# Selective-scan loop on the tensor engine: order of the B/C broadcasts and the y accumulation within each step

A Trainium2 kernel in raw Bass, reviewed for correctness before it was run.

## The reference

~~~python
import numpy as np
import jax
import jax.numpy as jnp
def _softmax(x, axis=-1):
    return jax.nn.softmax(x, axis=axis)
def _gelu(x):
    return jax.nn.gelu(x, approximate=True)
def _silu(x):
    return jax.nn.silu(x)
def _sigmoid(x):
    return jax.nn.sigmoid(x)
def _layernorm(x, axis=-1, eps=1e-05):
    m = jnp.mean(x, axis=axis, keepdims=True)
    v = jnp.var(x, axis=axis, keepdims=True)
    return (x - m) / jnp.sqrt(v + eps)
def _scatter_add(tgt, idx, src, axis=0):
    return tgt.at[idx].add(src)
def _segment_sum(src, seg, n):
    return jax.ops.segment_sum(src, seg, n)
kernel_name = 'mk_metaformer_d2_conv_nchw512_r4_996d38'
def setup_inputs(seed: int=0):
    np.random.seed(seed)
    _w = jnp.asarray
    def _rec_inputs():
        import jax
        import jax.numpy as jnp
        _gk = jax.random.key(seed)
        x = -0.0002928 + 1 * jax.random.normal(jax.random.fold_in(_gk, 1), (2, 128, 16, 16), jnp.float32)
        return x
    x = _rec_inputs()
    def _L0_conv_setup():
        import jax, jax.numpy as jnp
        import numpy as np
        DIM, D_STATE, EXPAND, D_CONV = (128, 16, 2, 4)
        D_INNER = EXPAND * DIM
        DT_RANK = (DIM + 15) // 16
        EPS = 1e-05
        def _clamp(x):
            return jnp.clip(x, -10.0, 10.0)
        def _layernorm(x, w, b):
            mu = x.mean(-1, keepdims=True)
            var = x.var(-1, keepdims=True)
            return (x - mu) * jax.lax.rsqrt(var + EPS) * w + b
        key = jax.random.key(seed)
        ks = jax.random.split(key, 8)
        B, H, W = (2, 16, 16)
        def rn(k, shape, s=0.02):
            return jax.random.normal(k, shape, jnp.float32) * s
        return {'x': jax.random.normal(ks[0], (B, DIM, H, W), jnp.float32), 'norm_w': jnp.ones((DIM,), jnp.float32), 'norm_b': jnp.zeros((DIM,), jnp.float32), 'in_proj_w': rn(ks[1], (2 * D_INNER, DIM)), 'conv_w': rn(ks[2], (D_INNER, 1, D_CONV), 0.1), 'conv_b': jnp.zeros((D_INNER,), jnp.float32), 'x_proj_w': rn(ks[3], (DT_RANK + 2 * D_STATE, D_INNER)), 'dt_proj_w': rn(ks[4], (D_INNER, DT_RANK), 0.1), 'dt_proj_b': jnp.log(jnp.expm1(jnp.full((D_INNER,), 0.01, jnp.float32))), 'A_log': jnp.log(jnp.broadcast_to(jnp.arange(1, D_STATE + 1, dtype=jnp.float32), (D_INNER, D_STATE))), 'D': jnp.ones((D_INNER,), jnp.float32), 'out_proj_w': rn(ks[5], (DIM, D_INNER))}
    _L0_conv_all = _L0_conv_setup()
    _L0_conv_in = {k: v for k, v in _L0_conv_all.items() if k in ('norm_w', 'norm_b', 'in_proj_w', 'conv_w', 'conv_b', 'x_proj_w', 'dt_proj_w', 'dt_proj_b', 'A_log', 'D', 'out_proj_w')}
    del _L0_conv_all
    def _L0_ffn_setup():
        import jax, jax.numpy as jnp
        import numpy as np
        NUM_EXPERTS = 8
        TOP_K = 2
        LN_EPS = 1e-05
        def _layernorm(x, g, b):
            mu = jnp.mean(x, axis=-1, keepdims=True)
            var = jnp.mean(jnp.square(x - mu), axis=-1, keepdims=True)
            return (x - mu) * jax.lax.rsqrt(var + LN_EPS) * g + b
        key = jax.random.key(seed)
        ks = jax.random.split(key, 8)
        B, S, D, F, E = (8, 1024, 128, 512, NUM_EXPERTS)
        return {'x': jax.random.normal(ks[0], (B, S, D), dtype=jnp.float32), 'gate_w': jax.random.normal(ks[1], (D, E), dtype=jnp.float32) * 0.02, 'w1': jax.random.normal(ks[2], (E, D, F), dtype=jnp.float32) * 0.02, 'b1': jnp.zeros((E, F), dtype=jnp.float32), 'w2': jax.random.normal(ks[3], (E, F, D), dtype=jnp.float32) * 0.02, 'b2': jnp.zeros((E, D), dtype=jnp.float32), 'ln_g': jnp.ones((D,), dtype=jnp.float32), 'ln_b': jnp.zeros((D,), dtype=jnp.float32)}
    _L0_ffn_all = _L0_ffn_setup()
    _L0_ffn_in = {k: v for k, v in _L0_ffn_all.items() if k in ('gate_w', 'w1', 'b1', 'w2', 'b2', 'ln_g', 'ln_b')}
    del _L0_ffn_all
    def _L1_conv_setup():
        import jax, jax.numpy as jnp
        import numpy as np
        EPS = 1e-06
        key = jax.random.key(seed)
        k1, k2 = jax.random.split(key)
        b, seq, d = (4, 128, 16)
        x = jax.random.normal(k1, (b, seq, d, d), dtype=jnp.float32)
        A = jax.random.uniform(k2, (d,), dtype=jnp.float32)
        return {'x': x, 'A': A}
    _L1_conv_all = _L1_conv_setup()
    _L1_conv_in = {k: v for k, v in _L1_conv_all.items() if k in ('A',)}
    del _L1_conv_all
    def _L1_ffn_setup():
        import jax, jax.numpy as jnp
        import numpy as np
        K = 2
        key = jax.random.key(seed)
        k1, k2, k3, k4 = jax.random.split(key, 4)
        B, L, D, H, E = (8, 256, 128, 256, 16)
        x = jax.random.normal(k1, (B, L, D), dtype=jnp.float32)
        W_gate = jax.random.normal(k2, (D, E), dtype=jnp.float32) * 0.02
        W1 = jax.random.normal(k3, (E, D, H), dtype=jnp.float32) * 0.02
        W2 = jax.random.normal(k4, (E, H, D), dtype=jnp.float32) * 0.02
        return {'x': x, 'W_gate': W_gate, 'W1': W1, 'W2': W2}
    _L1_ffn_all = _L1_ffn_setup()
    _L1_ffn_in = {k: v for k, v in _L1_ffn_all.items() if k in ('W_gate', 'W1', 'W2')}
    del _L1_ffn_all
    return {'x': x, 'L0_conv_norm_w': _L0_conv_in['norm_w'], 'L0_conv_norm_b': _L0_conv_in['norm_b'], 'L0_conv_in_proj_w': _L0_conv_in['in_proj_w'], 'L0_conv_conv_w': _L0_conv_in['conv_w'], 'L0_conv_conv_b': _L0_conv_in['conv_b'], 'L0_conv_x_proj_w': _L0_conv_in['x_proj_w'], 'L0_conv_dt_proj_w': _L0_conv_in['dt_proj_w'], 'L0_conv_dt_proj_b': _L0_conv_in['dt_proj_b'], 'L0_conv_A_log': _L0_conv_in['A_log'], 'L0_conv_D': _L0_conv_in['D'], 'L0_conv_out_proj_w': _L0_conv_in['out_proj_w'], 'L0_ffn_gate_w': _L0_ffn_in['gate_w'], 'L0_ffn_w1': _L0_ffn_in['w1'], 'L0_ffn_b1': _L0_ffn_in['b1'], 'L0_ffn_w2': _L0_ffn_in['w2'], 'L0_ffn_b2': _L0_ffn_in['b2'], 'L0_ffn_ln_g': _L0_ffn_in['ln_g'], 'L0_ffn_ln_b': _L0_ffn_in['ln_b'], 'L1_conv_A': _L1_conv_in['A'], 'L1_ffn_W_gate': _L1_ffn_in['W_gate'], 'L1_ffn_W1': _L1_ffn_in['W1'], 'L1_ffn_W2': _L1_ffn_in['W2']}
def reference(x, L0_conv_norm_w, L0_conv_norm_b, L0_conv_in_proj_w, L0_conv_conv_w, L0_conv_conv_b, L0_conv_x_proj_w, L0_conv_dt_proj_w, L0_conv_dt_proj_b, L0_conv_A_log, L0_conv_D, L0_conv_out_proj_w, L0_ffn_gate_w, L0_ffn_w1, L0_ffn_b1, L0_ffn_w2, L0_ffn_b2, L0_ffn_ln_g, L0_ffn_ln_b, L1_conv_A, L1_ffn_W_gate, L1_ffn_W1, L1_ffn_W2):
    import jax
    import jax.numpy as jnp
    def _L0_conv_ref(x, norm_w, norm_b, in_proj_w, conv_w, conv_b, x_proj_w, dt_proj_w, dt_proj_b, A_log, D, out_proj_w):
        import jax, jax.numpy as jnp
        import numpy as np
        DIM, D_STATE, EXPAND, D_CONV = (128, 16, 2, 4)
        D_INNER = EXPAND * DIM
        DT_RANK = (DIM + 15) // 16
        EPS = 1e-05
        def _clamp(x):
            return jnp.clip(x, -10.0, 10.0)
        def _layernorm(x, w, b):
            mu = x.mean(-1, keepdims=True)
            var = x.var(-1, keepdims=True)
            return (x - mu) * jax.lax.rsqrt(var + EPS) * w + b
        B, C, H, W = x.shape
        L = H * W
        x = _clamp(x)
        xs = x.reshape(B, C, L).transpose(0, 2, 1)
        xs = _clamp(_layernorm(xs, norm_w, norm_b))
        xz = xs @ in_proj_w.T
        xin, z = jnp.split(xz, 2, axis=-1)
        xc = jax.lax.conv_general_dilated(xin.transpose(0, 2, 1), conv_w, (1,), [(D_CONV - 1, 0)], feature_group_count=D_INNER)
        xc = jax.nn.silu(xc + conv_b[None, :, None]).transpose(0, 2, 1)
        xdbl = xc @ x_proj_w.T
        dt = xdbl[..., :DT_RANK]
        Bm = xdbl[..., DT_RANK:DT_RANK + D_STATE]
        Cm = xdbl[..., DT_RANK + D_STATE:]
        dt = jax.nn.softplus(dt @ dt_proj_w.T + dt_proj_b)
        A = -jnp.exp(A_log)
        def step(h, inp):
            dt_t, B_t, C_t, x_t = inp
            dA = jnp.exp(dt_t[..., None] * A)
            h = dA * h + (dt_t * x_t)[..., None] * B_t[:, None, :]
            y = jnp.einsum('bdn,bn->bd', h, C_t)
            return (h, y)
        scan_xs = (dt.transpose(1, 0, 2), Bm.transpose(1, 0, 2), Cm.transpose(1, 0, 2), xc.transpose(1, 0, 2))
        h0 = jnp.zeros((B, D_INNER, D_STATE), xc.dtype)
        _, ys = jax.lax.scan(step, h0, scan_xs)
        y = ys.transpose(1, 0, 2) + xc * D
        y = y * jax.nn.silu(z)
        out = y @ out_proj_w.T
        out = _clamp(out)
        out = _layernorm(out, jnp.ones((C,), out.dtype), jnp.zeros((C,), out.dtype))
        out = out.transpose(0, 2, 1).reshape(B, C, H, W)
        return _clamp(out)
    def _L0_ffn_ref(x, gate_w, w1, b1, w2, b2, ln_g, ln_b):
        import jax, jax.numpy as jnp
        import numpy as np
        NUM_EXPERTS = 8
        TOP_K = 2
        LN_EPS = 1e-05
        def _layernorm(x, g, b):
            mu = jnp.mean(x, axis=-1, keepdims=True)
            var = jnp.mean(jnp.square(x - mu), axis=-1, keepdims=True)
            return (x - mu) * jax.lax.rsqrt(var + LN_EPS) * g + b
        B, S, D = x.shape
        E = gate_w.shape[1]
        x_norm = _layernorm(x, ln_g, ln_b)
        xf = x_norm.reshape(B * S, D)
        logits = xf @ gate_w
        probs = jax.nn.softmax(logits, axis=-1)
        dispatch_w, expert_idx = jax.lax.top_k(probs, TOP_K)
        combine = jnp.sum(jax.nn.one_hot(expert_idx, E, dtype=xf.dtype) * dispatch_w[..., None], axis=1)
        out = jnp.zeros_like(xf)
        for e in range(E):
            h = jax.nn.gelu(xf @ w1[e] + b1[e], approximate=False)
            y = h @ w2[e] + b2[e]
            out = out + combine[:, e:e + 1] * y
        return x + out.reshape(B, S, D)
    def _L1_conv_ref(x, A):
        import jax, jax.numpy as jnp
        import numpy as np
        EPS = 1e-06
        b, seq, d, _ = x.shape
        log_A = jnp.log(jnp.clip(A, EPS))
        cs_A = jnp.cumsum(jnp.broadcast_to(log_A, (seq, d)), axis=0)
        log_M = cs_A[:, None, :] - cs_A[None, :, :]
        idx = jnp.arange(seq)
        mask = idx[:, None] >= idx[None, :]
        M = jnp.where(mask[:, :, None], jnp.exp(log_M), 0.0)
        out = jnp.einsum('tjr,bjrc->btrc', M, x)
        return out
    def _L1_ffn_ref(x, W_gate, W1, W2):
        import jax, jax.numpy as jnp
        import numpy as np
        K = 2
        B, L, D = x.shape
        E = W_gate.shape[1]
        xf = x.reshape(-1, D)
        T = xf.shape[0]
        probs = jax.nn.softmax(xf @ W_gate, axis=-1)
        top_g, top_i = jax.lax.top_k(probs, K)
        gates = jnp.zeros((T, E), dtype=x.dtype).at[jnp.arange(T)[:, None], top_i].set(top_g)
        def step(y, params):
            W1e, W2e, ge = params
            h = jax.nn.gelu(xf @ W1e, approximate=False)
            return (y + ge[:, None] * (h @ W2e), None)
        y0 = jnp.zeros((T, D), dtype=x.dtype)
        y, _ = jax.lax.scan(step, y0, (W1, W2, gates.T))
        return y.reshape(B, L, D)
    def _gn(v, G=32, eps=1e-05):
        B_, C_, H_, W_ = v.shape
        g = v.reshape(B_, G, C_ // G, H_, W_)
        m = jnp.mean(g, axis=(2, 3, 4), keepdims=True)
        s = jnp.var(g, axis=(2, 3, 4), keepdims=True)
        return ((g - m) / jnp.sqrt(s + eps)).reshape(v.shape)
    def _ln_c(v, eps=1e-06):
        m = jnp.mean(v, axis=1, keepdims=True)
        s = jnp.var(v, axis=1, keepdims=True)
        return (v - m) / jnp.sqrt(s + eps)
    def _ln_t(v, eps=1e-05):
        m = jnp.mean(v, axis=-1, keepdims=True)
        s = jnp.var(v, axis=-1, keepdims=True)
        return (v - m) / jnp.sqrt(s + eps)
    def _to_tokens(v):
        B_, C_, H_, W_ = v.shape
        return v.reshape(B_, C_, H_ * W_).transpose(0, 2, 1)
    def _from_tokens(t, like):
        B_, C_, H_, W_ = like.shape
        return t.transpose(0, 2, 1).reshape(B_, C_, H_, W_)
    x = x + _L0_conv_ref(_ln_c(x), L0_conv_norm_w, L0_conv_norm_b, L0_conv_in_proj_w, L0_conv_conv_w, L0_conv_conv_b, L0_conv_x_proj_w, L0_conv_dt_proj_w, L0_conv_dt_proj_b, L0_conv_A_log, L0_conv_D, L0_conv_out_proj_w)
    t = _to_tokens(x)
    t = t + _L0_ffn_ref(_ln_t(t), L0_ffn_gate_w, L0_ffn_w1, L0_ffn_b1, L0_ffn_w2, L0_ffn_b2, L0_ffn_ln_g, L0_ffn_ln_b)
    x = _from_tokens(t, x)
    x = x + _L1_conv_ref(_ln_c(x), L1_conv_A)
    t = _to_tokens(x)
    t = t + _L1_ffn_ref(_ln_t(t), L1_ffn_W_gate, L1_ffn_W1, L1_ffn_W2)
    x = _from_tokens(t, x)
    return x
_drawn_inputs = setup_inputs
def setup_inputs(seed=0):
    import zlib
    import numpy as np
    out = dict(_drawn_inputs(seed))
    spreads = {'L0_conv_norm_w': (1.0, 0.2),
     'L0_conv_norm_b': (0.0, 0.1),
     'L0_conv_conv_b': (0.0, 0.1),
     'L0_conv_dt_proj_b': (-4.600166320800781, 0.6),
     'L0_conv_D': (1.0, 0.2),
     'L0_ffn_b1': (0.0, 0.8),
     'L0_ffn_b2': (0.0, 0.758),
     'L0_ffn_ln_g': (1.0, 0.6),
     'L0_ffn_ln_b': (0.0, 0.8)}
    factors = {'L0_conv_x_proj_w': 29.346,
     'L0_conv_dt_proj_w': 111.204,
     'L0_conv_A_log': 8.0,
     'L0_ffn_gate_w': 5.174,
     'L0_ffn_w1': 8.0,
     'L0_ffn_w2': 8.0,
     'L1_ffn_W_gate': 8.0,
     'L1_ffn_W1': 8.0,
     'L1_ffn_W2': 8.0}
    for name, (base, spread) in spreads.items():
        noise = np.random.default_rng([zlib.crc32(name.encode()), seed]).standard_normal(out[name].shape)
        drawn = base * np.exp(spread * noise) if base else spread * noise
        out[name] = jnp.asarray(drawn.astype(out[name].dtype))
    for name, factor in factors.items():
        out[name] = (out[name] * factor).astype(out[name].dtype)
    return out
~~~

## The kernel before

This version passed the check below.

Parts that the change does not touch are left out, as marked.

~~~python
from contextlib import ExitStack
import numpy as np
import concourse.bass as bass
from concourse import mybir
F32 = mybir.dt.float32
F32R = mybir.dt.float32r
BF16 = mybir.dt.bfloat16
ALU = mybir.AluOpType
ACT = mybir.ActivationFunctionType
AX = mybir.AxisListType
NB = 2
C = 128
H = 16
T = 256
TT = T // 128
DI = 256
DC = DI // 128
NS = 16
TAPS = 4
DTR = 8
BC = 2 * NS
SPLIT = 3
XP = SPLIT * BC + DTR
DT0 = SPLIT * BC
EXPERTS = (8, 16)
UNITS = 16
UW = 256
UC = UW // 128
TOPK = 2
CLAMP = 10.0
RING = 2
ACC = TT * UNITS
COLS = {}
# ... lines 34 to 39 left out
PACKED = _at
SEMS = """
# ... lines 42 to 54 left out
def bass_metaformer(nc, x, packed, dt_rows, conv_w, w1_0, w2_0, b2, decay, w1_1, w2_1, out):
    with ExitStack() as ctx:
        def sb(name, shape, dt=F32):
            return ctx.enter_context(nc.sbuf_tensor(name, shape, dt))
# ... lines 59 to 140 left out
        b_ps = [ctx.enter_context(nc.psum_tensor(f"b_ps_{p}", [128, 2, T], F32)) for p in range(RING)]
        y_ps = ctx.enter_context(nc.psum_tensor("y_ps", [128, DC, T], F32))
        m_ps = ctx.enter_context(nc.psum_tensor("m_ps", [128, 512], F32))
        h_ps = [ctx.enter_context(nc.psum_tensor(f"h_ps_{p}", [128, UC, T], F32)) for p in range(RING)]
        o_ps = [ctx.enter_context(nc.psum_tensor(f"o_ps_{p}", [128, 2, T], F32)) for p in range(RING)]
# ... lines 146 to 153 left out
        s = {name: ctx.enter_context(nc.semaphore(name)) for name in SEMS}
# ... lines 155 to 437 left out
                nc.vector.tensor_scalar(dt_w[b][:], dt_e[b][:], 1.0, None, ALU.add).then_inc(s["onep_dt"], 1)
                dve.wait_ge(s["onep_dt"], b + 1)
                link(nc.vector.scalar_tensor_tensor(dt_e[b][:], dt_w[b][:], -1.0, dt_e[b][:], ALU.add, ALU.subtract))
                dve.wait_ge(s["ln_dt"], b + 1)
                link(nc.vector.tensor_tensor(dt_l[b][:], dt_l[b][:], dt_e[b][:], ALU.subtract))
                nc.vector.scalar_tensor_tensor(dt[b][:], dt_ps[b][:], 0.0, dt_l[b][:], ALU.max, ALU.add).then_inc(s["dt_ready"], 1)
                dve.wait_ge(s["dt_ready"], b + 1)
                link(nc.vector.tensor_tensor(dtx[b][:], dt[b][:], xc[b][:], ALU.mult))
            def scan(b):
                def input_n(n, p):
                    m = n + NS * b
                    dve.wait_ge(s["bc_ready"], m + 1)
                    nc.vector.tensor_tensor(dbx[p][:], dtx[b][:], bc_ps[p][0].rearrange("p (o t) -> p o t", o=1).to_broadcast([128, DC, T]),
                                            ALU.mult).then_inc(s["dbx_done"], 1)
                def scan_n(n, p):
                    m = n + NS * b
                    dve.wait_ge(s["dbx_done"], m + 1 + RING)
                    dve.wait_ge(s["da_done"], m + 1)
                    dve.wait_ge(s["hc_done"], m + 1)
                    nc.vector.tensor_tensor_scan(hs[p][:].rearrange("p c t -> p (c t)"),
                                                 da[p][:].rearrange("p c t -> p (c t)"),
                                                 dbx[p][:].rearrange("p c t -> p (c t)"),
                                                 0.0, ALU.mult, ALU.add).then_inc(s["h_done"], 1)
                input_n(0, 0)
                with dve.Fori(0, NS // RING - 1) as i:
                    for p in range(RING):
                        input_n(i * RING + (p + 1), 1 - p)
                        scan_n(i * RING + p, p)
                input_n(NS - 1, 1)
                scan_n(NS - 2, 0)
                scan_n(NS - 1, 1)
            def gate_out(b):
                dve.wait_ge(s["y_done"], NS * (b + 1) + RING)
                nc.vector.tensor_tensor(yz[b][:], y_ps[:], sz[b][:], ALU.mult).then_inc(s["yz_ready"], 1)
            def norm_out(b):
                dve.wait_ge(s["o_ps"], b + 1)
                link(clamp(norm_a[b][:], m_tok))
                statistics(b, norm_a[b], 1e-5, "var3")
                link(normalise(b, norm_b[b], norm_a[b], rstd[b], "rstd3", b))
                link(clamp(norm_b[b][:], norm_b[b][:]))
                link(nc.vector.tensor_tensor(t_tok[b][:], x_tok[b][:], norm_b[b][:], ALU.add))
                statistics(b, t_tok[b], 1e-5, "var4")
                link(normalise(b, xn_tok[b], t_tok[b], rstd[b], "rstd4", b))
                link(nc.vector.tensor_tensor(veps[b][:], rstd[b][:], rstd[b][:], ALU.mult))
                link(nc.vector.tensor_tensor(veps[b][:], veps[b][:], mv[b][:, :, 1], ALU.mult))
                nc.vector.tensor_scalar(veps[b][:], veps[b][:], 1e-5, None, ALU.add).then_inc(s["var5"], 1)
                link(nc.vector.tensor_tensor(t_tok[b][:], t_tok[b][:], xn_tok[b][:], ALU.add))
                dve.wait_ge(s["rstd5"], b + 1)
                for t in range(TT):
                    ins = nc.vector.tensor_scalar(xg_tok[b][:, t, :], xn_tok[b][:, t, :], rstd_b[b][:, t:t + 1], None, ALU.mult)
                ins.then_inc(s["xn_tok"], 1)
            def moe_in(layer, b):
                k = NB * layer + b
                dve.wait_ge(s["xn_ps"], k + 1)
                if layer == 0:
                    link(nc.vector.tensor_scalar(x_full[b][:], m_ps[:, 0:T], col("ln_g"), col("ln_b"), ALU.mult, ALU.add))
                else:
                    link(nc.vector.tensor_copy(x_full[b][:], m_ps[:, 0:T]))
                dve.sem_inc(s["x_full"], 1)
                link(nc.vector.tensor_copy(x_hi[b][:], x_full[b][:]))
                nc.vector.tensor_tensor(x_lo[b][:], x_full[b][:], x_hi[b][:].bitcast(F32), ALU.subtract).then_inc(s["xsplit"], 1)
            def route(layer, b):
                k, n = NB * layer + b, EXPERTS[layer]
                wide = [128, TT, n]
                pr, rest_p = prob[layer][b], left[layer][b]
                logits = m_ps[:, 0:TT * n].rearrange("p (t e) -> p t e", t=TT)
                dve.wait_ge(s["logit_ps"], k + 1)
                link(nc.vector.tensor_reduce(out=mx[b][:], in_=logits, op=ALU.max, axis=AX.X))
                nc.vector.tensor_tensor(z_sub[layer][b][:], logits,
                                        mx[b][:].rearrange("p (t o) -> p t o", o=1).to_broadcast(wide),
                                        ALU.subtract).then_inc(s["z_sub"], 1)
                dve.wait_ge(s["z_exp"], k + 1)
                link(nc.vector.tensor_reduce(out=zsum[b][:], in_=z_exp[layer][b][:], op=ALU.add, axis=AX.X))
                link(nc.vector.reciprocal(zsum[b][:], zsum[b][:]))
                link(nc.vector.tensor_tensor(pr[:, :, 0:n], z_exp[layer][b][:],
                                             zsum[b][:].rearrange("p (t o) -> p t o", o=1).to_broadcast(wide), ALU.mult))
                for t in range(TT):
                    ins = nc.vector.max(top8[b][:, t, :], pr[:, t, :])
                link(ins)
                link(nc.vector.tensor_copy(top2[b][:, :, 0:TOPK], top8[b][:, :, 0:TOPK]))
                for t in range(TT):
                    ins = nc.vector.match_replace(out=rest_p[:, t, :], in_to_replace=top2[b][:, t, :],
                                                  in_values=pr[:, t, :], imm_value=0.0)
                link(ins)
                if layer == 0:
                    link(nc.vector.tensor_tensor(comb8[b][:], pr[:, :, 0:n], rest_p[:, :, 0:n], ALU.subtract))
                    nc.vector.tensor_copy(comb[0][b][:].rearrange("p t (e o) -> p t e o", o=UNITS // n),
                                          comb8[b][:].rearrange("p t (e o) -> p t e o", o=1).to_broadcast([128, TT, n, UNITS // n])
                                          ).then_inc(s["comb_ready"], 1)
                else:
                    nc.vector.tensor_tensor(comb[1][b][:], pr[:, :, 0:n], rest_p[:, :, 0:n], ALU.subtract).then_inc(s["comb_ready"], 1)
            def bias2(b):
                dve.wait_ge(s["comb_ps"], b + 1)
                nc.vector.tensor_copy(combT[b][:], m_ps[0:EXPERTS[0], 0:T]).then_inc(s["combT_ready"], 1)
                dve.wait_ge(s["b2_ps"], b + 1)
                nc.vector.tensor_tensor(acc[b][:], t_tok[b][:], m_tok, ALU.add).then_inc(s["acc_started"], 1)
            def experts(layer, b, u0, u1):
                k = NB * layer + b
                def unit(u, p):
                    dve.wait_ge(s["w2_done"], u + (UNITS * k + 1 + RING))
                    for t in range(TT):
                        dve.wait_ge(s["acc_done"], u * TT + (ACC * k + TT + t + 1))
                        nc.vector.scalar_tensor_tensor(acc[k][:, t, :], o_ps[p][:, 0, 128 * t:128 * (t + 1)],
                                                       comb[layer][b][:, t, bass.ds(u, 1)], acc[k][:, t, :],
                                                       ALU.mult, ALU.add).then_inc(s["acc_done"], 1)
                if u0 == 0:
                    dve.wait_ge(s["comb_ready"], k + 1)
                    dve.wait_ge(s["acc_started"], k + 1)
                repeat(dve, u0, u1, unit)
            def mix_norm(b):
                dve.wait_ge(s["acc_done"], ACC * (b + 1) + RING * TT)
                statistics(b, acc[b], 1e-6, "v6")
                normalise(b, norm_a[b], acc[b], rstd[b], "rstd6", b).then_inc(s["lnc_tok"], 1)
            def mix_dve(b):
                dve.wait_ge(s["lnc_ps"], b + 1)
                nc.vector.tensor_copy(lnc[b][:], m_ps[:, 0:T]).then_inc(s["lnc_ready"], 1)
                dve.wait_ge(s["mix_ps"], b + 1)
                nc.vector.tensor_copy(mix[b][:], m_ps[:, T:2 * T]).then_inc(s["mix_ready"], 1)
            def mix_back(b):
                k = NB + b
                dve.wait_ge(s["mixT_ps"], b + 1)
                nc.vector.tensor_tensor(acc[k][:], acc[b][:], m_tok, ALU.add).then_inc(s["acc_started"], 1)
                dve.wait_ge(s["acc_started"], k + 1)
                statistics(b, acc[k], 1e-5, "v7")
                normalise(b, xg_tok[b], acc[k], rstd[b], "rstd7", b).then_inc(s["xn_tok"], 1)
            def store(b):
                dve.wait_ge(s["out_ps"], b + 1)
                nc.vector.tensor_copy(out_sb[b][:], m_ps[:, 0:T]).then_inc(s["out_sb"], 1)
            does = {"project": project, "step_size": step_size, "scan": scan, "gate_out": gate_out, "norm_out": norm_out,
                    "moe_in": moe_in, "route": route, "bias2": bias2, "experts": experts, "mix_norm": mix_norm,
                    "mix": mix_dve, "mix_back": mix_back, "store": store}
            for step, *arg in plan:
                does[step](*arg)
        @block.tensor
        def _(pe):
            pe.sem_inc(s["h_ready"], RING)
            pe.sem_inc(s["w2_done"], RING)
            pe.sem_inc(s["y_done"], RING)
            def to_channels(dst, src):
                for t in range(TT):
                    ins = nc.tensor.transpose(dst[:, 128 * t:128 * (t + 1)], src[:, t, :], ident[:])
                return ins
            def to_tokens(dst, src):
                for t in range(TT):
                    ins = nc.tensor.transpose(dst[:, t, :], src[:, 128 * t:128 * (t + 1)], ident[:])
                return ins
            def project(b):
                pe.wait_ge(s["ident_ready"], 1)
                pe.wait_ge(s["x_loaded"], 16)
                to_tokens(xt_ps[b], x_cm[:, b, :]).then_inc(s["xt_ps"], 1)
                pe.wait_ge(s["xs_tok"], b + 1)
                to_channels(xs_ps[b], norm_b[b]).then_inc(s["xs_ps"], 1)
                pe.wait_ge(s["taps_ready"], 1)
                pe.wait_ge(s["xs_ready"], b + 1)
                for c in range(DC):
                    for k in range(TAPS):
                        ins = nc.tensor.matmul(u_ps[b][:, c, :], taps_w[:, k, 128 * c:128 * (c + 1)], xs[b][:, k:k + T],
                                               start=(k == 0), stop=(k == TAPS - 1))
                ins.then_inc(s["u_ps"], 1)
                for c in range(DC):
                    ins = nc.tensor.matmul(z_ps[b][:, c, :], col("in_w")[:, DI + 128 * c:DI + 128 * (c + 1)],
                                           xs[b][:, TAPS - 1:TAPS - 1 + T], start=True, stop=True)
                ins.then_inc(s["z_ps"], 1)
            def step_size(b):
                pe.wait_ge(s["xproj_ready"], 1)
                pe.wait_ge(s["xc_ready"], b + 1)
                for c in range(DC):
                    ins = nc.tensor.matmul(xd_ps[b][0:XP, :], xproj_w[:, c, :], xc[b][:, c, :], start=(c == 0), stop=(c == DC - 1))
                ins.then_inc(s["xdbl_ps"], 1)
                pe.wait_ge(s["rows_loaded"], 16)
                pe.wait_ge(s["dtr_ready"], b + 1)
                for c in range(DC):
                    ins = nc.tensor.matmul(dt_ps[b][:, c, :], dtw[DT0:XP + 1, 128 * c:128 * (c + 1)], dtr[b][DT0:XP + 1, :],
                                           start=True, stop=True)
                ins.then_inc(s["dt_ps"], 1)
            def scan(b):
                def spread(n, p):
                    m = n + NS * b
                    pe.wait_ge(s["dbx_done"], m + 1)
                    pe.wait_ge(s["cb_done"], m + 1)
                    for i in range(2):
                        ins = nc.tensor.matmul(bc_ps[p][i], sel[:, bass.ds((n + NS * i) * 128, 128)], parts[b][:],
                                               start=True, stop=True)
                    ins.then_inc(s["bc_ready"], 1)
                def add(n, p, last=False):
                    pe.wait_ge(s["hc_done"], n + (NS * b + 1 + RING))
                    nc.tensor.matmul(y_ps[:], ident[:], hc[p][:], start=False, stop=last).then_inc(s["y_done"], 1)
                pe.wait_ge(s["sel_ready"], 1)
                pe.wait_ge(s["parts_ready"], NB)
                pe.wait_ge(s["dt_ready"], b + 1)
                spread(0, 0)
                spread(1, 1)
                pe.wait_ge(s["diag_ready"], 1)
                pe.wait_ge(s["xs_ready"], NB)
                if b:
                    pe.wait_ge(s["yz_ready"], b)
                for c in range(DC):
                    nc.tensor.matmul(y_ps[:, c, :], diag_d[:, c, :], xc[b][:, c, :], start=(c == 0), stop=False)
                with pe.Fori(0, NS // RING - 1) as i:
                    for p in range(RING):
                        add(i * RING + p, p)
                        spread(i * RING + (p + RING), p)
                add(NS - 2, 0)
                add(NS - 1, 1, last=True)
            def norm_out(b):
                pe.wait_ge(s["outw_ready"], 1)
                pe.wait_ge(s["yz_ready"], b + 1)
                for t in range(TT):
                    for c in range(DC):
                        ins = nc.tensor.matmul(m_tok[:, t, :], yz[b][:, c, 128 * t:128 * (t + 1)],
                                               outw_half[:, 128 * c:128 * (c + 1)], start=(c == 0), stop=(c == DC - 1))
                ins.then_inc(s["o_ps"], 1)
            def moe_in(layer, b):
                pe.wait_ge(s["xn_tok"], NB * layer + b + 1)
                to_channels(m_ps[:, 0:T], xg_tok[b]).then_inc(s["xn_ps"], 1)
            def route(layer, b):
                n = EXPERTS[layer]
                pe.wait_ge(s["x_full"], NB * layer + b + 1)
                for t in range(TT):
                    ins = nc.tensor.matmul(m_ps[:, n * t:n * (t + 1)], x_full[b][:, 128 * t:128 * (t + 1)], col(f"gate{layer}"),
                                           start=True, stop=True)
                ins.then_inc(s["logit_ps"], 1)
            def bias2(b):
                pe.wait_ge(s["comb_ready"], b + 1)
                for t in range(TT):
                    ins = nc.tensor.transpose(m_ps[0:EXPERTS[0], 128 * t:128 * (t + 1)], comb8[b][:, t, :], ident[:])
                ins.then_inc(s["comb_ps"], 1)
                pe.wait_ge(s["b2_loaded"], 16)
                pe.wait_ge(s["combT_ready"], b + 1)
                for t in range(TT):
                    ins = nc.tensor.matmul(m_tok[:, t, :], combT[b][:, 128 * t:128 * (t + 1)], b2_sb[:], start=True, stop=True)
                ins.then_inc(s["b2_ps"], 1)
            def experts(layer, b, u0, u1):
                k = NB * layer + b
                def hidden(u, p):
                    pe.wait_ge(s["w1_staged"], u + (UNITS * k + 1))
                    pe.wait_ge(s["gelu_done"], u + (UNITS * k + 1))
                    for c in range(UC):
                        at = slice(128 * c, 128 * (c + 1))
                        nc.tensor.matmul(h_ps[p][:, c, :], w1_hi[p][:, at], x_hi[b][:], start=True, stop=False)
                        nc.tensor.matmul(h_ps[p][:, c, :], w1_hi[p][:, at], x_lo[b][:], start=False, stop=False)
                        ins = nc.tensor.matmul(h_ps[p][:, c, :], w1_lo[p][:, at], x_hi[b][:], start=False, stop=True)
                    ins.then_inc(s["h_ready"], 1)
                def output(u, p):
                    pe.wait_ge(s["gelu_done"], u + (UNITS * k + 1 + RING))
                    pe.wait_ge(s["acc_done"], u * TT + (ACC * k + TT))
                    for t in range(TT):
                        for c in range(UC):
                            ins = nc.tensor.matmul(o_ps[p][:, 0, 128 * t:128 * (t + 1)], hid[p][:, c, 128 * t:128 * (t + 1)],
                                                   w2[layer][:, bass.ds(u * UC + c, 1), :], start=(c == 0), stop=(c == UC - 1))
                    ins.then_inc(s["w2_done"], 1)
                def unit(u, p):
                    hidden(u + 1, 1 - p)
                    output(u, p)
                if u0 == 0:
                    pe.wait_ge(s["xsplit"], k + 1)
                    if b == 0:
                        pe.wait_ge(s[f"w2_{layer}_loaded"], 32)
                    hidden(0, 0)
                if u1 == UNITS:
                    repeat(pe, u0, u1 - RING, unit)
                    hidden(UNITS - 1, 1)
                    output(UNITS - 2, 0)
                    output(UNITS - 1, 1)
                else:
                    repeat(pe, u0, u1, unit)
            def mix_pe(b):
                pe.wait_ge(s["lnc_tok"], b + 1)
                to_channels(m_ps[:, 0:T], norm_a[b]).then_inc(s["lnc_ps"], 1)
                pe.wait_ge(s["decay_ready"], 1)
                pe.wait_ge(s["lnc_ready"], b + 1)
                w = T // H
                for r in range(H):
                    ins = nc.tensor.matmul(m_ps[:, T + w * r:T + w * (r + 1)], decay_m[:, r, :], lnc[b][:, w * r:w * (r + 1)],
                                           start=True, stop=True)
                ins.then_inc(s["mix_ps"], 1)
            def mix_back(b):
                pe.wait_ge(s["mix_ready"], b + 1)
                to_tokens(m_tok, mix[b]).then_inc(s["mixT_ps"], 1)
            def store(b):
                pe.wait_ge(s["acc_done"], ACC * (NB + b + 1) + RING * TT)
                to_channels(m_ps[:, 0:T], acc[NB + b]).then_inc(s["out_ps"], 1)
            does = {"project": project, "step_size": step_size, "scan": scan, "norm_out": norm_out, "moe_in": moe_in,
                    "route": route, "bias2": bias2, "experts": experts, "mix": mix_pe, "mix_back": mix_back, "store": store}
            for step, *arg in plan:
                if step in does:
                    does[step](*arg)
def repeat(engine, first, end, unit):
    if end - first <= RING:
        for u in range(first, end):
            unit(u, u % RING)
        return
    with engine.Fori(0, (end - first) // RING) as i:
        for p in range(RING):
            unit(i * RING + (first + p), p)
def kernel(x, L0_conv_norm_w, L0_conv_norm_b, L0_conv_in_proj_w, L0_conv_conv_w, L0_conv_conv_b, L0_conv_x_proj_w,
           L0_conv_dt_proj_w, L0_conv_dt_proj_b, L0_conv_A_log, L0_conv_D, L0_conv_out_proj_w, L0_ffn_gate_w,
           L0_ffn_w1, L0_ffn_b1, L0_ffn_w2, L0_ffn_b2, L0_ffn_ln_g, L0_ffn_ln_b, L1_conv_A, L1_ffn_W_gate,
           L1_ffn_W1, L1_ffn_W2):
    import concourse.bacc as bacc
    from concourse.bass_utils import run_bass_kernel_spmd
    def chunks(a):
        a = np.asarray(a).reshape(-1, 128, np.asarray(a).size // np.asarray(a).shape[0])
        return a.transpose(1, 0, 2).reshape(128, -1)
    parts = {"in_w": np.asarray(L0_conv_in_proj_w).T, "out_w": chunks(np.asarray(L0_conv_out_proj_w).T),
             "xproj": chunks(np.asarray(L0_conv_x_proj_w).T), "conv_b": chunks(L0_conv_conv_b),
             "a_log": chunks(L0_conv_A_log), "d_skip": chunks(L0_conv_D), "norm_w": chunks(L0_conv_norm_w),
             "norm_b": chunks(L0_conv_norm_b), "ln_g": chunks(L0_ffn_ln_g), "ln_b": chunks(L0_ffn_ln_b),
             "gate0": np.asarray(L0_ffn_gate_w), "gate1": np.asarray(L1_ffn_W_gate),
             "b1": chunks(np.asarray(L0_ffn_b1).reshape(-1))}
    arrays = {
        "x_in": np.asarray(x).reshape(NB, C, T),
        "packed_in": np.concatenate([parts[name] for name in COLS], axis=1),
        "dt_rows_in": np.concatenate([np.asarray(L0_conv_dt_proj_w).T, np.asarray(L0_conv_dt_proj_b).reshape(1, DI)]),
        "conv_w_in": np.asarray(L0_conv_conv_w).reshape(DI, TAPS).T.reshape(1, TAPS * DI),
        "w1_0_in": np.asarray(L0_ffn_w1), "w2_0_in": np.asarray(L0_ffn_w2), "b2_in": np.asarray(L0_ffn_b2),
        "decay_in": np.asarray(L1_conv_A).reshape(1, H),
        "w1_1_in": np.asarray(L1_ffn_W1), "w2_1_in": np.asarray(L1_ffn_W2),
    }
    arrays = {name: np.ascontiguousarray(a) for name, a in arrays.items()}
    nc = bacc.Bacc("TRN2", target_bir_lowering=False, num_devices=1)
    ap = {name: nc.dram_tensor(name, a.shape, mybir.dt.from_np(a.dtype), kind="ExternalInput").ap()
          for name, a in arrays.items()}
    y = nc.dram_tensor("y_out", (NB, C, T), F32, kind="ExternalOutput").ap()
    bass_metaformer(nc, ap["x_in"].rearrange("b c t -> c b t"), ap["packed_in"], ap["dt_rows_in"],
                    ap["conv_w_in"].rearrange("o (k d) -> o k d", k=TAPS).to_broadcast([128, TAPS, DI]),
                    ap["w1_0_in"], ap["w2_0_in"], ap["b2_in"], ap["decay_in"].to_broadcast([128, H]),
                    ap["w1_1_in"], ap["w2_1_in"], y.rearrange("b c t -> c b t"))
    r = run_bass_kernel_spmd(nc, [arrays], core_ids=[0])
    return r.results[0]["y_out"].reshape(NB, C, H, T // H)
~~~

## The change

The tensor engine feeds the selective scan through a two-slot ring. `spread` broadcasts row n of B and C into PSUM, and `add` accumulates the finished product into `y_ps` through an identity matmul. The change issues the broadcast for step n+2 before the accumulation of step n. The refill of a slot then waits only for that slot's own readers, and no longer for the whole scan and multiply chain of step n. The vector engine, whose next instruction after the scan of n is the input product of n+2, should stall less.

~~~diff
--- before.py
+++ after.py
@@ -634,10 +634,10 @@
                 for c in range(DC):
                     nc.tensor.matmul(y_ps[:, c, :], diag_d[:, c, :], xc[b][:, c, :], start=(c == 0), stop=False)
                 with pe.Fori(0, NS // RING - 1) as i:
                     for p in range(RING):
+                        spread(i * RING + (p + RING), p)
                         add(i * RING + p, p)
-                        spread(i * RING + (p + RING), p)
                 add(NS - 2, 0)
                 add(NS - 1, 1, last=True)
             def norm_out(b):
                 pe.wait_ge(s["outw_ready"], 1)
~~~

## The check

The check is the build for the chip, then a run in the instruction-level simulator with its race detector on. The run must end, and the outputs must be finite and agree with the reference within bounds. The ways it can end:

A. it passes
B. a data race: two accesses to the same memory (SBUF, PSUM or DRAM) that nothing orders, a PSUM bank conflict among them
C. a semaphore race: a wait that different increments can meet, or an increment or clear that is not ordered with a wait and can change what the wait sees
D. deadlock or hang: instructions wait on each other for ever, whether the build finds the cycle, the simulator stops, or the run times out
E. NaN or inf turns up in an output or on the way
F. wrong values: finite, but they differ from the reference by more than the check allows
G. a read of memory that was never written or still holds another tile's data, or an access out of bounds
H. the build refuses the kernel: no space, an operand or instruction that the hardware rules do not allow, or a check of the builder such as low-precision accumulation
I. the chip stops the program with an error

## The review, before the run

**Trip counts.** `Fori(0, NS // RING - 1)` makes 7 trips of two. The spreads are 0 and 1 before the loop and 2..15 in it. The adds are 0..13 in the loop and 14, 15 after it. `bc_ready` and `y_done` each still gain 16 per batch, from the tensor engine alone and in step order, so no wait can be met by a different increment than before.

**PSUM slot `bc_ps[p]`.** It is written by `spread(n+2, p)` and read by `input_n(n)` (half 0) and by the C copy that raises `cb_done` (half 1). Before, `add(n)` came first, and its `hc_done` wait implied both reads. Now the explicit waits must carry the order. `pe.wait_ge(s["dbx_done"], m + 1)` with m = n+2 asks for n+3. `scan_n` waits for `m + 1 + RING` on the same semaphore, so it starts at 2, and n+3 means products 0..n are finished. `cb_done` also starts at 2, so `spread(0)` and `spread(1)` can pass before any copy. Both readers are therefore finished before the overwrite. For b = 1 everything shifts by 16.

**Deadlock.** `spread(n+2)` needs dbx(n) and cb(n). dbx(n) needs `spread(n)` and, by vector order, scan(n-2), which needs hc(n-4). cb(n) needs `spread(n)` and at most hc(n-2), which frees its SBUF slot. hc(n-2) needs add(n-4) through the `y_done` ring. Every one of these precedes `spread(n+2)` on the tensor engine, and nothing in the chain needs add(n). In the first trip, `spread(2)` needs only dbx(0) and cb(0).

**`y_ps`.** Only the tensor engine writes it during the scan, and the adds keep their order. The spreads write other banks, so their `start=True` does not clear the accumulation bits there. `gate_out` still waits for `NS * (b + 1) + RING`. Values and rounding are unchanged.

**`hs[p]`.** Scan(n) waits for `hc_done` >= m+1, which means hc(n-2) with the initial 2. This guard is explicit.

**`dbx[p]`.** This place deserves the least trust. The vector order is input(n+1), scan(n), input(n+2), scan(n+1). Input(n+2) overwrites the tile that scan(n), immediately before it, reads. Formerly `bc_ready` for n+2 came after add(n), hc(n) and scan(n), so a semaphore chain closed this write-after-read. Now `bc_ready` can arrive before scan(n) ends, and only program order on one engine remains. The Trainium skill's Vector engine page describes a pipeline drain between consecutive operations, and its warning about missing semaphores concerns read-after-write. A later instruction writing after an earlier one has read is ordered by the in-order stream. A detector that demanded a semaphore here would report a race. The write-after-write pair input(n), input(n+2) stays ordered through `dbx_done`, `spread` and `bc_ready`.

**`cb` and `da`, in parts not shown.** The copy of C for n+2 overwrites a tile that hc(n) reads, and the exponentials for n+2 overwrite `da[p]`, which scan(n) reads. If the copy waited only on `bc_ready`, the old order protected it and the new one would not. The visible code guards every ring slot explicitly, even where the old order made the guard redundant. Examples are the two waits in `spread` and the `hc_done` wait in `scan_n`. The initial RING credit on `hc_done` fits the same guard for `cb`, so the hidden guards probably exist.

**Bank conflicts.** The writes to `bc_ps[p]` wait for both readers of that slot. The other slot was already being read during a spread in the passing version. `y_ps` and `m_ps` are separate banks.

**Indices and build.** `sel` is indexed as before, up to (15 + 16) * 128. No shape, dtype or allocation changes, and no uninitialised read appears.

The ring waits seem written for exactly this order. The residual risk is a race on `dbx` or on a hidden `cb` guard.

A 0.64, B 0.28, C 0.02, D 0.03, E 0.005, F 0.01, G 0.005, H 0.005, I 0.005

Forecast: A.

## The result

The version failed with a data race.

~~~text
RaceCondition: Single-core race (core 0)
WRITE(dbx_0) without proper synchronization with prior op READ(dbx_0) which is DVE instruction #72, but this WRITE is only synchronized with DVE instructions through #70.
Prior Instruction I-1235 : DVE TensorScalarPtr wait:S[hc_done]>=R[DVE_tmp_1231] out=[dt.float32@hs_0_set:[[512, 128], [1, 512]]] in=[dt.float32@da_0_set:[[512, 128], [1, 512]], 0, dt.float32@dbx_0_set:[[512, 128], [1, 512]]] op0=AluOpType.mult reverse0=False op1=AluOpType.add reverse1=False apply_transpose=False is_tensor_scalar_addr=False is_scalar_tensor_tensor=True is_tensor_tensor_scan=True negate_second_output=False  update:S[h_done]++1
Current Instruction I-1237 : DVE TensorTensor wait:S[bc_ready]>=R[DVE_tmp_1228] out=[dt.float32@dbx_0_set:[[512, 128], [1, 512]]] in=[dt.float32@dtx_0_set:[[512, 128], [1, 512]], dt.float32@b_ps_0_set:[[512, 128], [0, 2], [1, 256]]] op=AluOpType.mult  update:S[dbx_done]++1
~~~

## The repair

A later version passed the same check. Against the failing version:

~~~diff
--- before.py
+++ after.py
@@ -440,18 +440,19 @@
                 link(nc.vector.scalar_tensor_tensor(dt_e[b][:], dt_w[b][:], -1.0, dt_e[b][:], ALU.add, ALU.subtract))
                 dve.wait_ge(s["ln_dt"], b + 1)
                 link(nc.vector.tensor_tensor(dt_l[b][:], dt_l[b][:], dt_e[b][:], ALU.subtract))
                 nc.vector.scalar_tensor_tensor(dt[b][:], dt_ps[b][:], 0.0, dt_l[b][:], ALU.max, ALU.add).then_inc(s["dt_ready"], 1)
                 dve.wait_ge(s["dt_ready"], b + 1)
                 link(nc.vector.tensor_tensor(dtx[b][:], dt[b][:], xc[b][:], ALU.mult))
             def scan(b):
                 def input_n(n, p):
                     m = n + NS * b
+                    dve.wait_ge(s["h_done"], m + 1)
                     dve.wait_ge(s["bc_ready"], m + 1)
                     nc.vector.tensor_tensor(dbx[p][:], dtx[b][:], bc_ps[p][0].rearrange("p (o t) -> p o t", o=1).to_broadcast([128, DC, T]),
                                             ALU.mult).then_inc(s["dbx_done"], 1)
                 def scan_n(n, p):
                     m = n + NS * b
                     dve.wait_ge(s["dbx_done"], m + 1 + RING)
                     dve.wait_ge(s["da_done"], m + 1)
                     dve.wait_ge(s["hc_done"], m + 1)
                     nc.vector.tensor_tensor_scan(hs[p][:].rearrange("p c t -> p (c t)"),
~~~

## Why

**The fault.** Each trip of the vector engine's loop runs, with n = i * RING, input(n+1), scan(n), input(n+2), scan(n+1). `scan_n(i * RING + p, p)` with p = 0 reads `dbx_0`. The next vector instruction is `input_n(i * RING + (p + 1), 1 - p)` with p = 1, which overwrites `dbx_0` for n+2. These are the two instructions in the message: the `is_tensor_tensor_scan=True` instruction with `dbx_0` as input, then the multiply with `dbx_0` as output. Both waits hold register values, which fits the loop body.

**What ordered them before.** `input_n` has one wait, `dve.wait_ge(s["bc_ready"], m + 1)`. In the old order the tensor engine ran `add(i * RING + p, p)` before the spread of n+2.
- That add waits for `hc_done` >= n + 3 at b = 0. With a starting credit of 2 this means product hc(n) is finished.
- hc(n) follows scan(n) through `h_done`; those lines are left out, and the earlier pass supports them.
- So scan(n) → hc(n) → add(n) → spread(n+2) → `bc_ready` → input(n+2) closed the write-after-read as a side effect.

**What is left after the change.** `spread(n+2)` now waits for `dbx_done` >= n + 3, which is input(n), and for `cb_done` >= n + 3. Neither covers scan(n).
- In the first trip the vector sequence is input(0), input(1), scan(0), input(2). If scan(0) is #72, input(0) is #70, and that is as far as the chain reaches.
- In a later trip the sequence is scan(n-1), input(n+1), scan(n), input(n+2). `add(n-1)` still precedes `spread(n+2)` and covers scan(n-1), again #70 if scan(n) is #72.
- Both counts match "only synchronized with DVE instructions through #70", provided the count takes compute instructions only. Counted over the lines left out as well, scan(0) is #72, so it was the first trip.

**The repair.** One line is added to `input_n`: `dve.wait_ge(s["h_done"], m + 1)`.
- For n+2 at b = 0 the wait is n + 3. With two starting credits, the value n + 3 arrives when scan(n) completes, the last reader of that slot.
- The credit line is left out, but the numbers fix it. input(1) waits for 2 before any scan has run, so fewer credits would hang; more would let the write pass before scan(n).
- At b = 1, input(0) waits for 17, which is scan 14 of batch 0, the last reader of slot 0. input(1) waits for 18, which is scan 15.
- The awaited scan always stands earlier on the same engine, so no cycle arises.

This is a real ordering by completion, so it supplies the missing edge and does not merely hide its absence. The repair leaves `spread` ahead of `add`. It also adds nothing for `cb`, `da`, `hs` or `bc_ps`, and that version passed, so with the new wait in place those slots needed no further guard to pass the check. Restoring the old order would also put the edge back, as the version before the change passed.

## On a chip

Nothing shown settles whether this write-after-read does harm on a chip. The Trainium skill's Vector engine page (VectorE: DVE Perf Modes) measures stale data only for a same-engine read-after-write; it says the drain is no data-visibility fence and that an instruction that is not held starts earlier. If the multiply's writes trail the scan's reads, `dbx` is not damaged, but the page does not state that for two instructions in flight, and it was not run.

## The review in hindsight

The review found the exact pair and the lost chain: "Now `bc_ready` can arrive before scan(n) ends, and only program order on one engine remains." It even added that a detector demanding a semaphore would report a race. It named the cause and still chose A.

The step that went wrong is "A later instruction writing after an earlier one has read is ordered by the in-order stream." That was assumed, on the strength of the drain and of a warning limited to read-after-write. The same Vector engine page says that the next operation may start before the earlier one ends when it is not held.

The kernel itself argued against the assumption. The vector engine waits on its own increments throughout, as in `dve.wait_ge(s["onep_dt"], b + 1)` right after the instruction that raises it. One such wait also covers an overwrite: the next instruction writes `dt_e`, which the awaited one read. `scan_n` likewise waits on the vector engine's own `dbx_done`. Against that habit, an `input_n` with no wait for the scan was an open edge.

The review also reasoned that "The visible code guards every ring slot explicitly", although it had just shown that `dbx` was not. Its closings of `bc_ps`, deadlock, `hs` and the accumulation agree with the repaired version's pass.

## What to carry to other kernels

When instructions are reordered on one engine, list every buffer whose reuse was protected only through a semaphore chain that passed through the moved instruction, buffers of other engines included. For each ring slot, find the waits that cover the completion of every reader of the old contents; a wait on the producer of the next input does not by itself do that. In raw code, count two vector-engine instructions that touch the same memory, at least one of them writing, as unordered for this race detector unless a wait or an explicit drain covers the earlier one's completion, write-after-read included.
